# A change to a kernel

A Trainium2 kernel in raw Bass. Each change is traced through the code before it is run; then its result is given, and at the end why.

## The inputs

From the reference program:

~~~python
kernel_name = 'mk_vit_tower_cls_d1_tok_img768_r4_6a9a7d'
~~~

The reference program's inputs, by name, type and shape:

~~~text
x: float32 [32, 3, 84, 84]
cls_tok: float32 [1, 1, 192]
L0_tok_W: float32 [192, 3, 16, 16]
L0_tok_b: float32 [192]
L0_attn_W_attn: float32 [192, 576]
L0_attn_b_attn: float32 [576]
L0_attn_W_proj: float32 [192, 192]
L0_attn_b_proj: float32 [192]
L0_ffn_norm1_w: float32 [192]
L0_ffn_w_qkv: float32 [192, 1152]
L0_ffn_w_out: float32 [768, 192]
L0_ffn_norm2_w: float32 [192]
L0_ffn_w_router: float32 [192, 16]
L0_ffn_w_gate_up: float32 [16, 192, 768]
L0_ffn_w_down: float32 [16, 384, 192]
~~~

## The kernel

This version passes the check below. Parts that the changes do not touch are left out, as marked.

~~~python
from contextlib import ExitStack
import numpy as np
import concourse.bass as bass
from concourse import mybir
F32 = mybir.dt.float32
I32 = mybir.dt.int32
U32 = mybir.dt.uint32
ALU = mybir.AluOpType
ACT = mybir.ActivationFunctionType
AX = mybir.AxisListType
IMAGES, CH, SIDE, PATCH = 32, 3, 84, 16
GRID = SIDE // PATCH
S = GRID * GRID + 1
D = 192
C = 96
PK = CH * PATCH * PATCH // 128
IPT = 4
TILES = IMAGES // IPT
GT = 2
GROUPS = TILES // GT
GI = GT * IPT
CT = GI * S
H1, HD1 = 12, 16
HC = C // HD1
G, R, HD2 = 3, 4, 64
# ... lines 26 to 29 left out
PADS = (32 - S) * IPT * TILES
# ... lines 31 to 47 left out
for _name, _w in (("pos", D), ("who", 128), ("eye", 128), ("neghalf", 2 * GT), ("number", TILES), ("spare", TABLE_TILES),
                  ("mask1", S), ("head_of_row", HC),
                  ("group_of_row", G), ("turn", 4 * S), ("before", 128), ("ones", 128),
# ... lines 51 to 56 left out
_F = {}
_n = 0
for _name, _w in (("bcls", D), ("wpatch", PK * D), ("wqkv1", 2 * 3 * D), ("wproj", 2 * D), ("small", 16),
                  ("bprow", D), ("wqk2", 2 * 5 * 2 * C), ("wv2", 2 * D), ("wout", 6 * D), ("wr", 2 * E),
                  ("w2row", D)):
    _F[_name] = (_n, _w)
    _n += _w
NFRONT = _n
# ... lines 65 to 68 left out
def build_tower(nc, xp, fw, cst, wgu, wdn, moe_in, slots, resid, parts, out):
    ctx = ExitStack()
    with ctx:
        def sb(name, shape, dt=F32):
            return ctx.enter_context(nc.sbuf_tensor(name, shape, dt))
        def sem(name):
            return ctx.enter_context(nc.semaphore(name))
        big = sb("experts", [128, GU0 + E * 3 * FF])
        front = sb("front", [128, NFRONT])
# ... lines 78 to 80 left out
        probs2 = sb("probs2", [104, GT * G * IPT * 32])
        by_key = sb("probs2_by_key", [128, G * GT * IPT * R * S])
        attended2 = sb("attended2", [128, (R + 2) * GT * 128])
# ... lines 84 to 97 left out
        ps = [ctx.enter_context(nc.psum_tensor(f"bank{i}", [128, 512], F32)) for i in range(8)]
        def const(name, rows=128):
            a, w = _C[name]
            return ct[0:rows, a:a + w]
        def fview(name, rows=128):
            a, w = _F[name]
            return front[0:rows, a:a + w]
        eye, mask1 = const("eye"), const("mask1")
        wpatch = fview("wpatch").rearrange("p (k n) -> p k n", k=PK)
        wqkv1 = fview("wqkv1", C).rearrange("p (c n) -> p c n", c=2)
        wproj = fview("wproj", C).rearrange("p (c n) -> p c n", c=2)
# ... lines 109 to 118 left out
        at = [arena0]
        def carve(n, rows=128):
# ... lines 121 to 123 left out
            return big[0:rows, a:a + n]
# ... lines 125 to 133 left out
        def stage_a(g, s, values):
# ... lines 135 to 140 left out
            w.q1_all = carve(2 * GT * 128).rearrange("p (c n) -> p c n", c=2)
            w.q1 = w.q1_all[0:C]
            w.k1 = carve(2 * CT, C).rearrange("p (c i k) -> p c i k", c=2, k=S)
            w.kbd_all = carve(2 * GI * HC * S).rearrange("p (c i h k) -> p c i h k", c=2, i=GI, h=HC)
            w.kbd = w.kbd_all[0:C]
            w.vbd = (carve(GI * D) if values is None else values[:, 0:GI * D])\
                .rearrange("p (t i g r d) -> p t i g r d", t=GT, i=IPT, g=G, r=4)
            w.scp = carve(NR * 32)
            w.s3 = w.scp.rearrange("p (h k) -> p h k", k=32)[:, :, 0:S]
            w.pT = carve(G * GT * 128)
            return w
        def stage_b(g, s, probs, keyed, attended):
            w = of_group(g, s)
            w.fTb = carve(2 * GT * 128, C)
            w.qr_all = carve(2 * R * CT).rearrange("p (e i r q) -> p e i r q", e=2, i=GI, r=R)
            w.qr = w.qr_all[0:C]
            w.tmp = carve(2 * 4 * CT, C).rearrange("p (b m e i q) -> p b m e i q", b=2, m=2, e=2, q=S)
            w.kr = carve(2 * CT, C).rearrange("p (e i k) -> p e i k", e=2, k=S)
            w.kbd2_all = carve(2 * GI * G * S).rearrange("p (e i g k) -> p e i g k", e=2, i=GI, g=G)
            w.kbd2 = w.kbd2_all[0:C]
            w.v2 = tokens()
# ... lines 162 to 168 stand in the diff
            return w
        xt_flat = xt[:, :, :].rearrange("p b n -> p (b n)")
        def patches(n):
            if n in (2, 3):
                return attended2[:, (n - 2) * PK * 128:(n - 1) * PK * 128]
            return xt[:, n % 2, :]
        set0 = set1 = at[0]
        A = [stage_a(g, 0, None) for g in range(1, GROUPS)]
        set1 = at[0]
        A = [stage_a(0, 1, by_key[:, :])] + A
        B = [stage_b(g, 1, probs2[:, :], by_key[:, :], attended2[:, :]) for g in range(GROUPS - 1)]
        B += [stage_b(3, 0, None, front[:, _F["wpatch"][0]:_F["small"][0]], xt_flat)]
        assert at[0] <= set1
        at = [0]
        def over(n, rows=128):
            a = at[0]
            at[0] += n
            assert at[0] <= NFRONT
            return front[0:rows, a:a + n]
        xy = over(STEPS * D)
        at = [0]
        def under(n, rows=128):
            a = at[0]
            at[0] += n
            assert at[0] <= G * GT * IPT * R * S
            return by_key[0:rows, a:a + n]
# ... lines 195 to 199 left out
        at = [0]
# ... lines 201 to 217 left out
        at = [0]
        def wide(n, rows=128):
# ... lines 220 to 222 left out
            return xt_flat[0:rows, a:a + n]
# ... lines 224 to 241 left out
        pads_set, fill_set, filled = sem("pads_set"), sem("fill_set"), sem("filled")
# ... lines 243 to 250 left out
        zt_done, zt_ready = sem("zt_done"), sem("zt_ready")
        k_done, q_done, k_ready, q_ready = sem("k_done"), sem("q_done"), sem("k_ready"), sem("q_ready")
        v_done, v_a = sem("v_done"), sem("v_a")
        kbd_ready = sem("kbd_ready")
        s_done = [sem("s_done_a"), sem("s_done_b")]
        mask_a, mask_b = sem("mask_a"), sem("mask_b")
        max_ready = [sem("max_ready_a"), sem("max_ready_b")]
        sub_ready = [sem("sub_ready_a"), sem("sub_ready_b")]
        exp_ready = [sem("exp_ready_a"), sem("exp_ready_b")]
        sum_ready = [sem("sum_ready_a"), sem("sum_ready_b")]
        rc_ready = [sem("rc_ready_a"), sem("rc_ready_b")]
        pt_done, pt_ready = sem("pt_done"), sem("pt_ready")
        o_done, o_ready = sem("o_done"), sem("o_ready")
        ot_done, ot_ready = sem("ot_done"), sem("ot_ready")
        proj_done, h1_ready = sem("proj_done"), sem("h1_ready")
        sq_ready = sem("sq_ready")
        u_ready = [sem("u_ready_a"), sem("u_ready_b")]
        ut_done, ut_ready = sem("ut_done"), sem("ut_ready")
        v2_done, v2_ready = sem("v2_done"), sem("v2_ready")
        eo_done = sem("eo_done")
# ... lines 271 to 277 stand in the diff
        hsum_ready = sem("hsum_ready")
        tokens_out = [sem("tokens_out0"), sem("tokens_out1")]
        mt_done, mt_ready = sem("mt_done"), sem("mt_ready")
        lg_done, lg_ready = sem("lg_done"), sem("lg_ready")
        r_dve, gap_ready, eg_ready = sem("r_dve"), sem("gap_ready"), sem("eg_ready")
        ohs_ready, ranks_done, ranks_read = sem("ohs_ready"), sem("ranks_done"), sem("ranks_read")
        gates_set, idx_ready, eid_ready = sem("gates_set"), sem("idx_ready"), sem("eid_ready")
        scattered, res_out = sem("scattered"), sem("res_out")
        known_in = [sem(f"known_in{n}") for n in range(len(KNOWN))]
        extra_in = [sem(f"extra_in{n}") for n in range(LISTED)]
        entry_in = [known_in[n] for n, (a, b) in enumerate(KNOWN) for _ in range(a, b)] + extra_in
        gathered = sem("gathered")
        xtr_done, xT_ready = sem("xtr_done"), sem("xT_ready")
        gate_done, up_done, sg_ready, hT_ready = sem("gate_done"), sem("up_done"), sem("sg_ready"), sem("hT_ready")
        hh_ready, htr_done = sem("hh_ready"), sem("htr_done")
        y_done, y_ready = sem("y_done"), sem("y_ready")
        NF = FF // 128
        def parts_of(j):
            return NF * min(j, E) + max(j - E, 0)
        gate_banks, up_banks = [ps[n] for n in (0, 1, 3)], [ps[n] for n in (2, 4, 7)]
        zeros_out = sem("zeros_out")
        y_out, flat_in = sem("y_out"), sem("flat_in")
        piece_in = [sem(f"piece_in{n}") for n in range(PIECES)]
        piece_sum, piece_ready, stored = sem("piece_sum"), sem("piece_ready"), sem("stored")
        block = ctx.enter_context(nc.Block())
        def tiles_used(eng):
            return eng.value_load(ei[0:1, 3 * LISTED:3 * LISTED + 1], min_val=E, max_val=STEPS)
        def load_late(eng, n):
            a = (E - LATE + n) * 3 * D
            eng.dma_start(big[:, a:a + 3 * D], wdn[:, a:a + 3 * D]).then_inc(late_in[n], 16)
            a = (LATE - 1 - n) * 3 * FF
            eng.dma_start(big[:, GU0 + a:GU0 + a + 3 * FF], wgu[:, a:a + 3 * FF]).then_inc(late_in[n], 16)
        def spread_values(copy, w, images, done):
            for i in images:
                for r in range(4):
                    last = copy(w.vbd[32 * r:32 * r + 32, :, i, :, r, :],
                                w.ps[0][32 * i:32 * i + 32, 0:GT * D]
                                .rearrange("p (t g r d) -> p t g r d", t=GT, g=G, r=4)[:, :, :, r, :])
            last.then_inc(done, 1)
        def stages(a_phases, b_phases):
            phases = {"A": a_phases, "B": b_phases}
            for (stage, g), (other, other_g) in zip(LEAD, FOLLOW):
                for n in range(1, PHASES + 1):
                    turn = [(stage, g), (other, other_g)]
                    if stage == "B" and other == "A" and n == A_FIRST:
                        turn.reverse()
                    for what, group in turn:
                        phases[what][n - 1](group)
        def nothing(g):
            pass
        def piece(n):
            return slice(n * (FLAT // PIECES), (n + 1) * (FLAT // PIECES))
        def flat(rows):
            return rows.rearrange("a n -> (a n)").rearrange("(p m) -> p m", p=128)
        @block.sync
        def _(sp):
            def load_x(n):
                if n >= 4:
                    sp.wait_ge(patch_done, n - 1 if n >= 6 else n - 3)
                sp.dma_start(patches(n), xp[n]).then_inc(x_in[n % 4], 16)
            def load_front(name, last, done):
                a, b = _F[name][0], sum(_F[last])
                sp.dma_start(front[:, a:b], fw[:, a:b]).then_inc(done, 16)
            load_x(0)
            load_front("bcls", "wpatch", patch_w_in)
# ... lines 343 to 345 left out
            load_front("wqkv1", "small", attn_w_in)
            load_front("bprow", "bprow", bias_in)
            lo = (E // 2) * 3 * FF
            real_rows = moe_in[0:TOKENS, :].rearrange("(t i q) n -> i q t n", i=IPT, q=S)
            def tokens_to_dram(g):
                sp.wait_ge(u_ready[1], g * GT + GT)
                for i in range(IPT):
                    sp.dma_start(real_rows[i][:, g * GT:g * GT + GT, :],
                                 B[g].u[32 * i:32 * i + S, :, :]).then_inc(tokens_out[g % 2], 16)
            for g in range(GROUPS):
# ... lines 356 to 376 left out
            for g in range(1, GROUPS):
                tokens_to_dram(g)
            dst = resid.rearrange("(t i q) n -> i q t n", i=IPT, q=S)
            sp.wait_ge(hsum_ready, GROUPS)
            for i in range(IPT):
# ... lines 382 to 393 left out
            sp.wait_ge(res_out, 16 * IPT)
            sp.dma_start(flat_h, flat(resid)).then_inc(flat_in, 16)
            sp.wait_ge(hsum_ready, GROUPS)
            sp.wait_ge(lg_ready, GROUPS)
# ... lines 398 to 404 left out
            for n in range(PIECES):
                cols = piece(n)
                sp.dma_start(halves[0][:, cols], flat(parts[0:TOKENS, :])[:, cols]).then_inc(piece_in[n], 16)
            for n in range(0, PIECES, 2):
                sp.wait_ge(piece_ready, n + 1)
                sp.dma_start(flat(out)[:, piece(n)], halves[0][:, piece(n)]).then_inc(stored, 16)
            sp.wait_ge(stored, 16 * PIECES)
        @block.gpsimd
        def _(pool):
            pool.memset(zeros[:, :], 0.0).then_inc(fill_set, 1)
            pool.memset(empty[:, :, :], 0.0).then_inc(fill_set, 1)
            for g in range(2):
                pool.memset(A[g].vbd, 0.0).then_inc(pads_a, 1)
                pool.memset(A[g].scp.rearrange("p (h k) -> p h k", k=32)[:, :, S:32], 0.0).then_inc(pads_a, 1)
            pool.wait_ge(first_in, 16)
            pool.wait_ge(fill_set, 2)
            pool.tensor_copy(empty[:, :, 1].bitcast(I32), const("spare")).then_inc(fill_set, 1)
            pool.iota(empty[:, :, 2].bitcast(I32), [[1, TABLE_TILES]], base=TOPK * TOKENS,
                      channel_multiplier=TABLE_TILES).then_inc(fill_set, 1)
            for k in range(TOPK):
# ... lines 425 to 433 stand in the diff
                pool.tensor_tensor(rs[s][:, 0:cols], ve[s][:, 0:cols], const("neghalf")[:, 0:cols], ALU.pow)\
                    .then_inc(rs_ready[n], 1)
            def a1(g):
                w = A[g]
                rstd(g, 0)
            def a2(g):
                w = A[g]
                if g == 0:
                    pool.wait_ge(bias_in, 16)
                pool.wait_ge(z_ready[0], g + 1)
                pool.tensor_tensor(w.h, w.h, bprow.unsqueeze(1).to_broadcast([128, GT, D]), ALU.add).then_inc(hb_ready, 1)
            def a3(g):
                if g == 1:
# ... lines 447 to 465 stand in the diff
            def b1(g):
                w = B[g]
# ... lines 468 to 475 stand in the diff
                    pool.wait_ge(rope_mul, g * 5 + (n + 1))
                    to = w.kr if n == 0 else w.qr[:, :, :, n - 1, :]
                    pool.tensor_tensor(to, w.tmp[:, n % 2, :, 0], w.tmp[:, n % 2, :, 1], ALU.add).then_inc(rope_add, 1)
                    if n == 0 and g < 2:
                        pool.wait_ge(rope_add, g * 5 + 1)
                        for e in range(2):
                            last = pool.tensor_tensor(
                                w.kbd2[:, e], w.kr[:, e].unsqueeze(2).to_broadcast([C, GI, G, S]),
                                const("group_of_row", C).unsqueeze(1).unsqueeze(3).to_broadcast([C, GI, G, S]),
                                ALU.mult)
                        last.then_inc(kbd2_ready, 1)
            def b6(g):
                w = B[g]
                rstd(g, 3)
                pool.wait_ge(x2_ready, g * 2 + 2)
                pool.tensor_tensor(hsum[:, bass.ds(g * GT, GT), :], w.hB, w.zB, ALU.add).then_inc(hsum_ready, 1)
            def scatter(q, rows):
                pool.wait_ge(filled, 16)
                pool.wait_ge(fill_set, 4 + 2 * TOPK)
                pool.wait_ge(gates_set, TOPK * (q + 1))
                pool.wait_ge(idx_ready, q + 1)
                for n in rows:
# ... lines 498 to 504 stand in the diff
                phase(3)
            scatter(0, range(3))
            b6(2)
            scatter(0, range(3, 5))
            b6(3)
            scatter(0, range(5, TOPK * RT))
            pool.wait_ge(pv2_done, 9)
            pool.memset(xT[:, 128:384], 0.0).then_inc(x_zeros, 1)
            scatter(1, range(TOPK * RT))
            pool.wait_ge(tokens_out[0], 2 * 16 * IPT)
            pool.wait_ge(tokens_out[1], 2 * 16 * IPT)
            pool.wait_ge(zeros_out, 16)
            def gather(j):
                pool.wait_ge(entry_in[j], 16)
                pool.indirect_dma_start(xy[:, j * D:j * D + D], None, moe_in,
                                        bass.IndirectOffsetOnAxis(entry[:, j * 3 + 1:j * 3 + 2].bitcast(I32), 0)
                                        ).then_inc(gathered, 16)
            def scatter_y(j):
                pool.wait_ge(y_ready, j + 1)
                pool.indirect_dma_start(parts, bass.IndirectOffsetOnAxis(entry[:, j * 3 + 2:j * 3 + 3].bitcast(I32), 0),
                                        xy[:, j * D:j * D + D], None).then_inc(y_out, 16)
            def gather_ahead(j):
                pool.wait_ge(gathered, j * 16)
                gather(j)
            gather(0)
            for j in range(1, AHEAD):
                gather_ahead(j)
            pool.wait_ge(eid_ready, 1)
            used = tiles_used(pool)
            for j in range(E):
                scatter_y(j)
# ... lines 536 to 547 left out
        def _(act):
# ... lines 549 to 552 left out
            for g in range(2):
                act.activation(A[g].q1_all[C:128].rearrange("p c (i q) -> p (c i) q", q=32),
                               eye[C:128, C:128].unsqueeze(1).to_broadcast([32, 2 * GI, 32]), ACT.Copy)
                act.activation(A[g].kbd_all[C:128].rearrange("p c i h k -> p (c i h) k"),
                               mask1[C:128].unsqueeze(1).to_broadcast([32, 2 * GI * HC, S]), ACT.Copy).then_inc(mask_a, 1)
            def mask_rows(w):
                act.activation(w.qr_all[C:C + S, 0].rearrange("p i r q -> p (i r) q"),
                               eye[C:C + S, C:C + S].unsqueeze(1).to_broadcast([S, GI * R, S]), ACT.Copy)
                act.activation(w.kbd2_all[C:C + S, 0].rearrange("p i g k -> p (i g) k"),
                               mask1[C:C + S].unsqueeze(1).to_broadcast([S, GI * G, S]), ACT.Copy).then_inc(mask_b, 1)
            def a2(g):
                w = A[g]
                act.wait_ge(zt_done, g + 1)
                act.activation(w.fTa, w.ps[1][0:C, :], ACT.Copy).then_inc(zt_ready, 1)
            def copy_values(w, images):
                spread_values(lambda to, src: act.activation(to, src, ACT.Copy), w, images, v_a)
            def a3(g):
# ... lines 570 to 573 left out
                for c in range(2):
                    act.activation(w.k1[:, c].rearrange("p i k -> p (i k)"), w.ps[2][0:C, CT * c:CT * c + CT],
                                   ACT.Identity, bias=small[:, 2 + c:3 + c]).then_inc(k_ready, 1)
                act.wait_ge(q_done, g + 1)
# ... lines 578 to 585 left out
            def a4(g):
# ... lines 587 to 589 left out
            def a5(g):
                w = A[g]
                act.wait_ge(pt_done, g * 2 + 1)
                act.activation(w.pT[:, 0:512], w.ps[3][:, :], ACT.Copy).then_inc(pt_ready, 1)
                act.wait_ge(pt_done, g * 2 + 2)
                act.activation(w.pT[:, 512:768], w.ps[0][:, 0:256], ACT.Copy).then_inc(pt_ready, 1)
# ... lines 596 to 599 left out
                    act.activation(w.fTa[:, 256 * c:256 * c + 256], w.ps[2][0:C, 256 * c:256 * c + 256], ACT.Identity,
                                   bias=small[:, 4 + c:5 + c]).then_inc(ot_ready, 1)
            def b1(g):
                w = B[g]
                act.wait_ge(ut_done, g + 1)
                for c in range(2):
                    act.activation(w.fTb[:, 256 * c:256 * c + 256], w.ps[0][0:C, 256 * c:256 * c + 256], ACT.Identity,
                                   scale=small[:, 6 + c:7 + c]).then_inc(ut_ready, 1)
                if g in (0, 3):
                    mask_rows(w)
            def b2(g):
                w = B[g]
                act.wait_ge(v2_done, g + 1)
                act.activation(w.v2.rearrange("p t n -> p (t n)"), w.ps[1][:, 0:GT * D], ACT.Copy).then_inc(v2_ready, 1)
            def b3(g):
                w = B[g]
                act.wait_ge(sub_ready[1], g + 1)
                act.activation(w.sc[0:104, :], w.sc[0:104, :], ACT.Exp, scale=HD2 ** -0.5).then_inc(exp_ready[1], 1)
                if g < 2:
                    copy_values(A[g + 2], (2, 3))
            def b4(g):
# ... lines 621 to 631 stand in the diff
                act.activation(w.ot2a[:, :, 0, :].rearrange("p r (i q) -> p r i q", i=IPT)[:, :, :, 0:S],
                               w.ps[0][:, 0:IPT * R * S].rearrange("p (i r q) -> p r i q", i=IPT, r=R),
                               ACT.Copy).then_inc(ot2_a, 1)
                act.wait_ge(pv2_done, g * 3 + 3)
                for t in range(GT):
                    last = act.activation(w.ot2b[:, :, t, :].rearrange("p r (i q) -> p r i q", i=IPT)[:, :, :, 0:S],
                                          w.ps[2][:, CT * t:CT * t + CT].rearrange("p (i r q) -> p r i q", i=IPT, r=2),
                                          ACT.Copy)
                last.then_inc(ot2_a, 1)
            def b6(g):
                w = B[g]
                for t in range(GT):
                    act.wait_ge(x2_ready, g * 2 + (t + 1))
                    act.activation(w.u[:, t, :], w.zB[:, t, :], ACT.Square,
                                   accum_out=ms[:, t:t + 1]).then_inc(sq_ready, 1)
            def b7(g):
                w = B[g]
                act.wait_ge(mt_done, g + 1)
                act.activation(w.fTb, w.ps[1][0:C, :], ACT.Copy).then_inc(mt_ready, 1)
            def gate_exp(q):
                act.wait_ge(gap_ready, q + 1)
                act.activation(eg[:, :], gap[:, :], ACT.Exp).then_inc(eg_ready, 1)
            def copy_ranks(q):
                act.wait_ge(ranks_done, q + 1)
                act.activation(ranks[:, :], ps[5][:, RANKS:], ACT.Copy).then_inc(ranks_read, 1)
            def keys(g):
                w = B[g]
                act.wait_ge(rope_add, g * 5 + 1)
                for n in range(G):
                    last = act.activation(w.kbd2[:, :, :, n, :], w.kr, ACT.Identity,
                                          scale=const("group_of_row", C)[:, n:n + 1])
                last.then_inc(kbd2_ready, 1)
            stages([nothing, a2, a3, a4, a5, nothing, a7, nothing], [b1, b2, b3, b4, b5, b6, b7, nothing])
# ... lines 665 to 684 left out
            act.wait_ge(lg_ready, GROUPS)
            act.wait_ge(hsum_ready, GROUPS)
            act.wait_ge(tokens_out[0], 2 * 16 * IPT)
            act.wait_ge(tokens_out[1], 2 * 16 * IPT)
# ... lines 689 to 692 left out
            def copy_x(j):
                act.wait_ge(xtr_done, j + 1)
                act.activation(xT[:, 0:128], ps[6][:, 0:128], ACT.Copy)
                for half in range(2):
                    last = act.activation(xT[64 * half:64 * half + 64, 128 + 128 * half:256 + 128 * half],
                                          ps[6][0:64, 128:256], ACT.Copy)
# ... lines 699 to 706 left out
            def copy_h(j):
                act.wait_ge(htr_done, j - E + 1)
                act.activation(hT[j % 2], ps[4][:, 0:FF], ACT.Copy).then_inc(hT_ready, 1)
# ... lines 710 to 731 left out
        def _(dve):
# ... lines 733 to 752 left out
            def softmax(g, n, w, rows):
                s3 = w.s3
                banks = [w.ps[(1 if n == 0 else 0) + t][0:rows, 0:12 * S].rearrange("p (h k) -> p h k", h=12)
                         for t in range(GT)]
                for t in range(GT):
                    dve.wait_ge(s_done[n], g * GT + (t + 1))
                    dve.tensor_reduce(mx[w.s][0:rows, 12 * t:12 * t + 12], banks[t], AX.X, ALU.max)\
                       .then_inc(max_ready[n], 1)
                for t in range(GT):
                    dve.wait_ge(max_ready[n], g * GT + (t + 1))
                    last = dve.tensor_tensor(s3[:, 12 * t:12 * t + 12, :], banks[t],
                                             mx[w.s][0:rows, 12 * t:12 * t + 12].unsqueeze(2).to_broadcast([rows, 12, S]),
                                             ALU.subtract)
                last.then_inc(sub_ready[n], 1)
            def row_sums(g, n, w, rows):
                s3 = w.s3
                dve.wait_ge(exp_ready[n], g + 1)
                dve.tensor_reduce(sm[w.s][0:rows, :], s3, AX.X, ALU.add).then_inc(sum_ready[n], 1)
                dve.wait_ge(sum_ready[n], g + 1)
                dve.reciprocal(rc[w.s][0:rows, :], sm[w.s][0:rows, :]).then_inc(rc_ready[n], 1)
# ... lines 773 to 783 left out
            def a1(g):
# ... lines 785 to 791 left out
            def a3(g):
# ... lines 793 to 801 left out
            def a4(g):
# ... lines 803 to 809 left out
            def a6(g):
                w = A[g]
                dve.wait_ge(o_done, g + 1)
                dve.tensor_tensor(w.o1.rearrange("p t (h d) -> p (t h) d", h=H1),
                                  w.ps[1][:, 0:GT * D].rearrange("p (h d) -> p h d", d=HD1),
                                  rc[w.s][:, :].unsqueeze(2).to_broadcast([128, NR, HD1]), ALU.mult).then_inc(o_ready, 1)
            def a8(g):
# ... lines 817 to 824 left out
                if g >= 2:
                    dve.wait_ge(tokens_out[g % 2], 16 * IPT)
# ... lines 827 to 829 left out
            def b2(g):
                w = B[g]
                for n in range(5):
# ... lines 833 to 835 left out
                    eo = w.ps[(2, 3, 0)[n % 3]][0:C, 0:2 * CT].rearrange("p (e i q) -> p e i q", e=2, i=GI)
                    turn = const("turn", C).rearrange("p (m e q) -> p m e q", m=2, e=2)
                    for m in range(2):
                        last = dve.tensor_tensor(w.tmp[:, n % 2, m], eo,
                                                 turn[:, m].unsqueeze(2).to_broadcast([C, 2, GI, S]), ALU.mult)
                    last.then_inc(rope_mul, 1)
            def b3(g):
                softmax(g, 1, B[g], 104)
                weigh(g)
            def weigh(g):
                w = B[g]
                row_sums(g, 1, w, 104)
                dve.wait_ge(pads_set, 1 if B[g].s else 2)
                for t in range(GT):
                    last = dve.tensor_tensor(
                        w.p2[:, t, :, :, 0:S],
                        w.sc[0:104, t * 12 * S:(t + 1) * 12 * S].rearrange("p (i g k) -> p g i k", i=IPT, g=G),
                        rc[w.s][0:104, 12 * t:12 * t + 12].rearrange("p (i g) -> p g i", i=IPT).unsqueeze(3)
                        .to_broadcast([104, G, IPT, S]), ALU.mult)
                last.then_inc(p2_ready, 1)
            def b4(g):
                w = B[g]
# ... lines 858 to 867 stand in the diff
                dve.tensor_copy(w.ot2a[:, :, 1, :].rearrange("p r (i q) -> p r i q", i=IPT)[:, :, :, 0:S],
                                w.ps[1][:, 0:IPT * R * S].rearrange("p (i r q) -> p r i q", i=IPT, r=R)).then_inc(ot2_d, 1)
            def b6(g):
                w = B[g]
                for t in range(GT):
                    dve.wait_ge(wo_done, g * GT + (t + 1))
                    dve.tensor_tensor(w.zB[:, t, :], w.ps[(3, 0)[t]][:, 0:D], w.zB[:, t, :], ALU.add).then_inc(x2_ready, 1)
                dve.wait_ge(sq_ready, g * GT + GT)
                dve.tensor_scalar(ve[1][:, :], ms[:, :], 1.0 / D, RMS_EPS, ALU.mult, ALU.add).then_inc(ve_ready[3], 1)
                dve.wait_ge(rs_ready[3], g + 1)
                for t in range(GT):
                    dve.scalar_tensor_tensor(w.u[:, t, :], w.zB[:, t, :], rs[1][:, t:t + 1], w2row,
                                             ALU.mult, ALU.mult).then_inc(u_ready[1], 1)
            def b8(g):
                w = B[g]
                dve.wait_ge(lg_done, g + 1)
                dve.tensor_copy(lg[:, bass.ds(g * (GT * E), GT * E)], w.ps[2][:, 0:GT * E]).then_inc(lg_ready, 1)
            done = [0]
            def then(ins):
                done[0] += 1
                ins.then_inc(r_dve, 1)
                dve.wait_ge(r_dve, done[0])
            def choose(q):
                ts = range(RT * q, RT * q + RT)
                tiles = slice(RT * q, RT * q + RT)
# ... lines 893 to 907 left out
            def place(q):
                tiles = slice(RT * q, RT * q + RT)
# ... lines 910 to 929 left out
            stages([a1, nothing, a3, a4, a5, a6, nothing, a8], [nothing, b2, b3, b4, b5, b6, nothing, b8])
# ... lines 931 to 1005 left out
        def _(pe):
            mm = pe.matmul
# ... lines 1008 to 1017 left out
            def keep_busy(bank, count):
                for _ in range(count):
                    mm(bank[:, 0:96], eye, eye[:, 0:96], start=True, stop=True)
            def patch(g, t):
# ... lines 1022 to 1026 left out
                for k in range(PK):
                    last = mm(bank[:, D * t:D * t + D], patches(n)[:, 128 * k:128 * k + 128], wpatch[:, k, :],
                              start=(k == 0), stop=(k == PK - 1))
                last.then_inc(patch_done, 1)
            def a1(g):
# ... lines 1032 to 1034 left out
            def a2(g):
# ... lines 1036 to 1040 left out
            def a3(g):
# ... lines 1042 to 1045 left out
                for c in range(2):
                    for k in range(2):
                        last = mm(w.ps[2][0:C, CT * c:CT * c + CT], wqkv1[:, k, D + C * c:D + C * c + C], real(w.fTa, k),
                                  start=(k == 0), stop=(k == 1))
                last.then_inc(k_done, 1)
                for t in range(GT):
                    for k in range(2):
                        last = mm(w.ps[0][:, D * t:D * t + D], w.fTa[:, 256 * k + 128 * t:256 * k + 128 * t + 128],
                                  wqkv1[:, k, 2 * D:3 * D], start=(k == 0), stop=(k == 1))
# ... lines 1055 to 1057 left out
                for c in range(2):
                    for k in range(2):
                        last = mm(w.ps[3][0:C, 256 * c:256 * c + 256], wqkv1[:, k, C * c:C * c + C],
                                  w.fTa[:, 256 * k:256 * k + 256], start=(k == 0), stop=(k == 1))
                last.then_inc(q_done, 1)
            def a4(g):
# ... lines 1064 to 1069 left out
                for t in range(GT):
                    for i in range(IPT):
                        for c in range(2):
                            last = mm(w.ps[1 + t][32 * i:32 * i + 32, HC * S * c:HC * S * (c + 1)],
                                      w.q1_all[:, c, 128 * t + 32 * i:128 * t + 32 * i + 32],
                                      w.kbd_all[:, c, IPT * t + i].rearrange("p h k -> p (h k)"), start=True, stop=True,
                                      tile_position=(0, 32 * i))
                    last.then_inc(s_done[0], 1)
            def a5(g):
# ... lines 1079 to 1085 left out
                for n in range(G):
# ... lines 1087 to 1092 left out
            def a6(g):
                w = A[g]
                pe.wait_ge(pt_ready, g * 2 + 2)
                for t in range(GT):
                    for i in range(IPT):
                        for n in range(G):
                            a = 256 * n + 128 * t + 32 * i
                            last = mm(w.ps[1][32 * i:32 * i + 32, D * t + 64 * n:D * t + 64 * n + 64], w.pT[:, a:a + 32],
                                      w.vbd[:, t, i, n].rearrange("p r d -> p (r d)"), start=True, stop=True,
                                      tile_position=(0, 32 * i))
                last.then_inc(o_done, 1)
# ... lines 1104 to 1107 left out
            def a8(g):
                w = A[g]
                pe.wait_ge(ot_ready, g * 2 + 2)
                for t in range(GT):
                    for k in range(2):
                        last = mm(w.ps[3][:, D * t:D * t + D], w.fTa[:, 256 * k + 128 * t:256 * k + 128 * t + 128],
                                  wproj[:, k, :], start=(k == 0), stop=(k == 1))
# ... lines 1115 to 1120 left out
            def b2(g):
# ... lines 1122 to 1124 left out
                for t in range(GT):
                    for k in range(2):
                        last = mm(w.ps[1][:, D * t:D * t + D], w.fTb[:, 256 * k + 128 * t:256 * k + 128 * t + 128],
# ... lines 1128 to 1131 left out
                for n in range(5):
                    if n >= 3:
                        pe.wait_ge(rope_mul, g * 5 + (n - 2))
                    for e in range(2):
                        for k in range(2):
                            last = mm(w.ps[(2, 3, 0)[n % 3]][0:C, CT * e:CT * e + CT], wqk2[:, k, (n + 4) % 5, e, :],
                                      real(w.fTb, k), start=(k == 0), stop=(k == 1))
                    last.then_inc(eo_done, 1)
            def b3(g):
# ... lines 1141 to 1147 left out
                for t in range(GT):
                    for i in range(IPT):
                        for e in range(2):
                            last = mm(w.ps[t][0:104, G * S * i:G * S * (i + 1)],
                                      w.qr_all[0:(C + S, C)[e], e, IPT * t + i].rearrange("p r q -> p (r q)"),
                                      w.kbd2_all[0:(C + S, C)[e], e, IPT * t + i].rearrange("p g k -> p (g k)"),
                                      start=(e == 0), stop=(e == 1))
                    last.then_inc(s_done[1], 1)
            def b4(g):
                w = B[g]
                if g == 0:
                    for t in range(GT):
                        patch(3, t)
                else:
                    keep_busy(w.ps[3], (0, 14, 4, 0)[g])
                pe.wait_ge(p2_ready, g + 1)
                for n in range(G):
                    for t in range(GT):
                        a = (n % 2) * GT * 104 + 104 * t
                        last = pe.transpose(w.ps[(2, 2, 3)[n]][:, a:a + 104], w.p2[:, t, n].rearrange("p i k -> p (i k)"),
                                            eye[0:104, 0:104])
                    if n:
# ... lines 1170 to 1188 stand in the diff
                pe.wait_ge(ot2_a, g * 2 + 2)
                pe.wait_ge(ot2_d, g + 1)
                for t in tiles:
                    for k in range(6):
                        last = mm(w.ps[(3, 0)[t]][:, 0:D], w.ot2a[:, k, t, :] if k < R else w.ot2b[:, k - R, t, :],
                                  wout[:, k, :], start=(k == 0), stop=(k == 5))
                    last.then_inc(wo_done, 1)
            def b7(g):
                w = B[g]
                keep_busy(w.ps[1], (7, 7, 0, 8)[g])
                turned(w.ps[1], w.u, lambda t: (u_ready[1], g * GT + t + 1)).then_inc(mt_done, 1)
            def b8(g):
                w = B[g]
                pe.wait_ge(mt_ready, g + 1)
                for t in range(GT):
                    for k in range(2):
                        last = mm(w.ps[2][:, E * t:E * t + E], w.fTb[:, 256 * k + 128 * t:256 * k + 128 * t + 128],
                                  wr[:, k, :], start=(k == 0), stop=(k == 1))
                last.then_inc(lg_done, 1)
            pe.wait_ge(first_in, 16)
            pe.wait_ge(patch_w_in, 16)
            mm(ps[0][:, 0:D], const("who", 2), bcls, start=True, stop=True).then_inc(base_done, 1)
            pe.wait_ge(base_ready, 1)
            def ranks(q):
                if q:
                    keep_busy(ps[5], 8)
                pe.wait_ge(ohs_ready, q + 1)
                if q == 0:
                    pe.wait_ge(v2_ready, 3)
                flat = ohs[:, :, :].rearrange("p t e -> p (t e)")
                mm(ps[5][:, RANKS:RANKS + RT * E], const("before"), flat, start=True, stop=True)
                mm(ps[5][:, RANKS + RT * E:RANKS + 2 * RT * E], const("ones"), flat,
                   start=True, stop=True).then_inc(ranks_done, 1)
            stages([a1, a2, a3, a4, a5, a6, a7, a8], [b1, b2, b3, b4, b5, b6, b7, b8])
# ... lines 1223 to 1248 left out
            def gate_and_up(j):
                banks = (gate_banks, up_banks)
                a = GU0 + (E - 1 - j) * 3 * FF
                for c in range(NF):
                    for half in range(2):
                        rows = slice(64 * half, 64 * half + 64)
                        mm(banks[half][c][:, 0:128], big[rows, a + 2 * FF + 128 * c:a + 2 * FF + 128 * c + 128],
                           xT[rows, 128 + 128 * half:256 + 128 * half],
                           start=True, stop=False, tile_position=(64 * half, 0))
                for half, done in enumerate((gate_done, up_done)):
                    for c in range(NF):
                        b = a + FF * half + 128 * c
                        mm(banks[half][c][:, 0:128], big[:, b:b + 128], xT[:, 0:128], start=False, stop=True)\
                            .then_inc(done, 1)
            def gate_and_up_wide(e):
                for half, done in enumerate((gate_done, up_done)):
                    mm(ps[2 * half][:, 0:FF], xT[:, 128 + 128 * half:256 + 128 * half],
                       big[:, bass.ds(e * (3 * FF) + (GU0 + 2 * FF), FF)], start=True, stop=False)
                    mm(ps[2 * half][:, 0:FF], xT[:, 0:128], big[:, bass.ds(e * (3 * FF) + (GU0 + FF * half), FF)],
# ... lines 1268 to 1273 left out
            def down(j, e):
# ... lines 1275 to 1277 left out
                for k in range(NF):
                    w = big[:, j * 3 * D + D * k:j * 3 * D + D * k + D] if j < E else big[:, bass.ds(e * (3 * D) + D * k, D)]
                    last = mm(ps[5][:, 0:D], hT[j % 2][:, 128 * k:128 * k + 128], w, start=(k == 0), stop=(k == NF - 1))
# ... lines 1281 to 1316 left out
def table_of_constants():
# ... lines 1318 to 1320 left out
        at, w = _C[name]
        t[:a.shape[0], at:at + w] = a.reshape(a.shape[0], w)
    row = np.arange(128)
# ... lines 1324 to 1329 left out
    for b in range(IPT):
# ... lines 1331 to 1335 left out
    put("group_of_row", row[:C, None] // J == np.arange(G))
# ... lines 1337 to 1355 left out
    put("number", np.arange(TILES)[None, :] * IPT * S + ((row // 32) * S + np.minimum(q, S - 1))[:, None])
    put("spare", TOKENS + np.arange(128 * TABLE_TILES).reshape(128, TABLE_TILES) % 128)
    return t
def kernel(x, cls_tok, L0_tok_W, L0_tok_b, L0_attn_W_attn, L0_attn_b_attn, L0_attn_W_proj, L0_attn_b_proj,
# ... lines 1360 to 1370 left out
    def put(name, a):
        at, w = _F[name]
# ... lines 1373 to 1375 left out
    put("wpatch", chunks(f(L0_tok_W).reshape(D, -1).T, PK))
    put("wqkv1", chunks(f(L0_attn_W_attn), 2))
    put("wproj", chunks(f(L0_attn_W_proj), 2))
    wq = f(L0_ffn_w_qkv)
    q = wq[:, :G * R * HD2].reshape(D, G, R, J, 2).transpose(0, 2, 4, 1, 3)
    k = wq[:, G * R * HD2:G * (R + 1) * HD2].reshape(D, G, J, 2).transpose(0, 3, 1, 2)[:, None]
    put("wqk2", chunks(np.concatenate([q, k], 1).reshape(D, -1), 2))
    put("wv2", chunks(wq[:, G * (R + 1) * HD2:], 2))
    wo = f(L0_ffn_w_out).reshape(G * R, HD2, D)
    put("wout", np.stack([wo[[r, R + r]].reshape(128, D) for r in range(R)]
# ... lines 1386 to 1389 left out
    at = _F["small"][0]
    fw[:C, at:at + 8] = cols
    at = _F["bcls"][0]
# ... lines 1393 to 1411 left out
~~~

## The check

Each version is built for the chip and then run in the instruction-level simulator with its race detector on. The run must end, and the outputs must be finite and agree with the reference within bounds. A version can fail by a data race, a semaphore race, a deadlock, NaN or inf, wrong values, a read of memory that it has not written, or a refusal by the build. The simulator fills memory that was never written with NaN and refuses most reads of bytes that still belong to an earlier tile. The race detector takes semaphore waits and drains, with what follows from them, as order. Queue order serves between TensorE's matmuls and transposes, except in the row-tile case below; on another engine it does not order a compute instruction's write after an earlier compute instruction's read, whatever the distance. It also counts as data races, when nothing orders them, two engines on one PSUM bank and 32-partition quadrant, reads included; two matmuls from different row tiles of one tiling mode into one bank and quadrant; and two Pool instructions in which different Q7 cores both read or both write the same 16 partitions, the cores being counted from each operand's start partition. A wait on an engine's compute instruction covers its earlier compute instructions. Most reads of SBUF or PSUM bytes last written under another tensor's name are refused, padding included.

## Change 1, to the kernel above

~~~diff
--- before.py
+++ after.py
@@ -162,7 +162,8 @@
             w.sc = carve(NR * S)
             w.s3 = w.sc[0:104, :].rearrange("p (h k) -> p h k", k=S)
             w.p2 = (carve(GT * G * IPT * 32, 104) if probs is None else probs[0:104, :]).rearrange("p (t g i k) -> p t g i k", t=GT, g=G, i=IPT)
-            w.pbd = keyed[:, 0:G * GT * CT * 2].rearrange("p (g t i n) -> p g t i n", g=G, t=GT, i=IPT)
+            w.pk = keyed[:, 0:G * GT * R * S]
+            w.by_key = w.pk.rearrange("p (g t n) -> p g t n", g=G, t=GT)
             n = GT * 128
             w.ot2a = attended[:, 0:R * n].rearrange("p (r t n) -> p r t n", r=R, t=GT)
             w.ot2b = attended[:, R * n:(R + 2) * n].rearrange("p (r t n) -> p r t n", r=2, t=GT)
@@ -271,7 +272,7 @@
         rope_mul, rope_add = sem("rope_mul"), sem("rope_add")
         kbd2_ready = sem("kbd2_ready")
         p2_ready = sem("p2_ready")
-        pt2_done, pbd_a, pbd_d = sem("pt2_done"), sem("pbd_a"), sem("pbd_d")
+        pt2_done, pk_a, pk_d = sem("pt2_done"), sem("pk_a"), sem("pk_d")
         pv2_done = sem("pv2_done")
         ot2_a, ot2_d = sem("ot2_a"), sem("ot2_d")
         wo_done, x2_ready = sem("wo_done"), sem("x2_ready")
@@ -425,9 +426,6 @@
                 pool.tensor_copy(pay[:, k, :, 1].bitcast(I32), const("number")).then_inc(fill_set, 1)
                 pool.tensor_scalar(pay[:, k, :, 2].bitcast(I32), const("number"), float(k * TOKENS), None, ALU.add)\
                     .then_inc(fill_set, 1)
-            begin = _F["wpatch"][0]
-            ends = (_F["wqkv1"][0], _F["wproj"][0], begin + G * GT * CT * 2)
-            late_pads = [front[:, a:b] for a, b in zip((begin,) + ends[:2], ends)]
             def rstd(g, n):
                 s, cols = ((0, GT), (0, 2 * GT), None, (1, GT))[n]
                 pool.wait_ge(ve_ready[n], g + 1)
@@ -447,19 +445,12 @@
                     pool.memset(B[0].p2[:, :, :, :, S:32], 0.0)
                     pool.wait_ge(patch_done, 4)
                     pool.memset(B[0].ot2a, 0.0)
-                    pool.memset(B[0].ot2b, 0.0)
+                    pool.memset(B[0].ot2b, 0.0).then_inc(pads_set, 1)
             def a4(g):
                 if g == 3:
                     pool.wait_ge(patch_done, TILES)
                     pool.memset(B[3].ot2a, 0.0)
                     pool.memset(B[3].ot2b, 0.0)
-                    pool.memset(late_pads[0], 0.0)
-                    pool.wait_ge(q_done, GROUPS)
-                    pool.memset(late_pads[1], 0.0)
-            def a6(g):
-                if g == 0:
-                    pool.wait_ge(o_done, 1)
-                    pool.memset(B[0].pbd, 0.0).then_inc(pads_set, 1)
             def a8(g):
                 w = A[g]
                 rstd(g, 1)
@@ -468,8 +459,7 @@
                 if B[g].s == 0:
                     pool.wait_ge(proj_done, GROUPS)
                     pool.wait_ge(z_ready[1], GROUPS)
-                    pool.memset(B[g].p2[:, :, :, :, S:32], 0.0)
-                    pool.memset(late_pads[2], 0.0).then_inc(pads_set, 1)
+                    pool.memset(B[g].p2[:, :, :, :, S:32], 0.0).then_inc(pads_set, 1)
             def b2(g):
                 w = B[g]
                 for n in range(5):
@@ -498,7 +488,7 @@
                     t, k = q * RT + n // TOPK, n % TOPK
                     pool.indirect_dma_start(slots, bass.IndirectOffsetOnAxis(sidx[:, k, t:t + 1], 0),
                                             pay[:, k, t, :], None).then_inc(scattered, 16)
-            stages([a1, a2, a3, a4, nothing, a6, nothing, a8],
+            stages([a1, a2, a3, a4, nothing, nothing, nothing, a8],
                    [b1, b2, nothing, nothing, nothing, b6, nothing, nothing])
             for phase in (b1, b2):
                 phase(2)
@@ -621,11 +611,7 @@
                 w = B[g]
                 act.wait_ge(pads_set, 1 if B[g].s else 2)
                 act.wait_ge(pt2_done, g * 2 + 1)
-                for i in range(IPT):
-                    rows = slice(32 * i, 32 * i + 32)
-                    last = act.activation(w.pbd[rows, 0:2, :, i, :].rearrange("p g t n -> p (g t) n"),
-                                          w.ps[2][rows, 0:4 * 104].rearrange("p (a n) -> p a n", a=4), ACT.Copy)
-                last.then_inc(pbd_a, 1)
+                act.activation(w.pk[:, 0:4 * 104], w.ps[2][:, 0:4 * 104], ACT.Copy).then_inc(pk_a, 1)
             def b5(g):
                 w = B[g]
                 act.wait_ge(pv2_done, g * 3 + 1)
@@ -858,10 +844,7 @@
                 if g == 0:
                     embed(3)
                 dve.wait_ge(pt2_done, g * 2 + 2)
-                for i in range(IPT):
-                    rows = slice(32 * i, 32 * i + 32)
-                    last = dve.tensor_copy(w.pbd[rows, 2, :, i, :], w.ps[3][rows, 0:2 * 104].rearrange("p (a n) -> p a n", a=2))
-                last.then_inc(pbd_d, 1)
+                dve.tensor_copy(w.pk[:, 4 * 104:6 * 104], w.ps[3][:, 0:2 * 104]).then_inc(pk_d, 1)
             def b5(g):
                 w = B[g]
                 dve.wait_ge(pv2_done, g * 3 + 2)
@@ -1170,19 +1153,23 @@
                         last.then_inc(pt2_done, 1)
             def b5(g):
                 w = B[g]
-                pe.wait_ge(pbd_a, g + 1)
-                pe.wait_ge(pbd_d, g + 1)
+                pe.wait_ge(pk_a, g + 1)
                 for t in range(GT):
                     for n in range(2):
-                        last = mm(w.ps[t][64 * n:64 * n + 64, 0:IPT * R * S], w.v2[:, t, 64 * n:64 * n + 64],
-                                  w.pbd[:, n, t].rearrange("p i n -> p (i n)"), start=True, stop=True,
-                                  tile_position=(0, 64 * n))
+                        for i in range(IPT):
+                            rows = slice(32 * i, 32 * i + 32)
+                            last = mm(w.ps[t][64 * n:64 * n + 64, R * S * i:R * S * (i + 1)], w.v2[rows, t, 64 * n:64 * n + 64],
+                                      w.by_key[rows, n, t], start=True, stop=True, tile_position=(32 * i, 64 * n))
                     last.then_inc(pv2_done, 1)
+                pe.wait_ge(pk_d, g + 1)
                 for t in range(GT):
                     for odd in range(2):
-                        last = mm(w.ps[2][64 * odd:64 * odd + 64, CT * t:CT * t + CT], w.v2[:, t, 128:192],
-                                  w.pbd[:, 2, t].rearrange("p i (r o q) -> p i r o q", r=2, o=2)[:, :, :, odd, :],
-                                  start=True, stop=True, tile_position=(0, 64 * odd))
+                        for i in range(IPT):
+                            rows = slice(32 * i, 32 * i + 32)
+                            a = CT * t + 2 * S * i
+                            last = mm(w.ps[2][64 * odd:64 * odd + 64, a:a + 2 * S], w.v2[rows, t, 128:192],
+                                      w.by_key[rows, 2, t].rearrange("p (r o q) -> p r o q", r=2, o=2)[:, :, odd, :],
+                                      start=True, stop=True, tile_position=(32 * i, 64 * odd))
                 last.then_inc(pv2_done, 1)
             def b6(g, tiles=range(GT)):
                 w = B[g]
~~~

### Trace

1. Hunks in order.
- `stage_b`: `w.pbd` becomes `w.pk`, 3·2·4·26 = 624 columns of `keyed`, and `w.by_key` [p, g, t, 104].
- Semaphores `pbd_a`/`pbd_d` become `pk_a`/`pk_d`.
- Pool loses `late_pads` (front).
- Pool `a3` now increments `pads_set` after the `ot2b` memset.
- `a4(3)` loses two memsets and the `q_done` wait, and `a6(0)` is gone with its `o_done` wait.
- `b1` for set 0 raises `pads_set` after the `p2` memset.
- The Pool `stages` list loses `a6`.
- ACT `b4` becomes one copy of 416 columns from bank 2.
- DVE `b4` becomes one copy of 208 columns from bank 3.
- PE `b5` splits each matmul into four 32-row ones at `tile_position=(32 * i, 64 * n)` or `(32 * i, 64 * odd)`, and waits `pk_d` later.

2. Is `w.pk` in bounds and fully written before use? CT = 8·26 = 208 and `keyed[:, 0:624]`. For groups 0 to 2 `keyed` is `by_key` with 3·2·4·4·26 = 2496 columns. For group 3 it is front from `wpatch` to `small`, starting with 1152 columns of `wpatch`. ACT writes columns 0 to 415 on 128 partitions and DVE writes 416 to 623. Together that is 624 columns with no hole, so the removed zero fills are not needed for coverage.

3. Are the source columns in PSUM written? The transposes take `w.p2[:, t, n]` as [104, 4·32] and give [128, 104] at `a = (n % 2) * 208 + 104 * t`. For n=0, a is 0 and 104 in bank 2. For n=1, a is 208 and 312 in bank 2. For n=2, a is 0 and 104 in bank 3. All 128 partitions are written. The order g, t, n of `w.by_key` matches: (0,0) at 0, (0,1) at 104, (1,0) at 208, (2,0) at 416.

4. Do the pad keys still carry zeros? Rows 26 to 31 of each 32 block come from `p2[..., S:32]`. Pool sets these by `pool.memset(B[0].p2[:, :, :, :, S:32], 0.0)` in `a3(1)`, covered by the later `pads_set` increment, and for group 3 in `b1`. DVE waits `pads_set` in `weigh` before writing `p2`, and the transposes follow `p2_ready`. The values are finite and zero.

5. Does `pads_set` still reach its counts? `a3(1)` gives 1. `b1` runs for all groups, but `if B[g].s == 0` holds only for group 3, giving 2. Waits are `1 if B[g].s else 2`. Nothing is left waiting on an absent increment, and no remaining Pool line needs `a6`.

6. What order did the removed `o_done` wait give? `A[0].vbd` lives in `by_key`, read by PE in `a6(0)`. ACT writes `B[0].pk` into it after `act.wait_ge(pt2_done, g * 2 + 1)`. That transpose is later on PE than `a6(0)` in the pipeline. Matmuls and transposes complete in program order, and a wait on one of them covers the earlier ones, so this write-after-read is ordered. DVE `b4` has the same cover by `pt2_done`. For group 3, the pipeline has run the last `patch` and its reads of `wpatch` long before the `pt2_done` of group 3; 624 is below 1152, so `wqkv1` is not touched.

7. Does moving `pk_d` later expose anything? The first half of `b5` reads groups n=0,1 from columns 0 to 415, all written by ACT. It writes banks `w.ps[0]` and `w.ps[1]`. DVE may still read `w.ps[3]`, a different bank. The second half reads columns 416 on, after `pe.wait_ge(pk_d, g + 1)`, and writes bank 2, whose ACT read ended before `pk_a`. These pairs close.

8. Are the operands of the new matmuls aligned? At i=1, n=0, t=0: stationary `w.v2[32:64, 0, 0:64]`, moving `w.by_key[32:64, 0, 0]`, 104 columns, output `w.ps[0][0:64, 104:208]`. Input partitions start at 32 and the output at 0, agreeing with `(32, 0)`. At i=3, n=1: rows 96 to 127, output partitions 64 to 127, columns 312 to 415, position (96, 64). Start partitions 0/32/64/96 are legal row positions. The tile is 32 rows by 64 columns; non-square tiles appear already in `gate_and_up` (64 by 128) and `a4` (128 by 32). No refusal shows.

9. What does the arithmetic give? The block-diagonal product of image i used only rows 32i to 32i+31, as does the new one. Second half: `a = 208t + 52i`, 52 columns from (r, q) with `odd` fixed, so layout (i, r, q) matches the ACT reader in `b5`. Each matmul has `start=True, stop=True` on disjoint columns, and a later start clears only bits, so earlier data survives. Values would be right if the writes were ordered.

10. Are those writes ordered among themselves? For t=0, n=0 the loop issues positions (0,0), (32,0), (64,0), (96,0), one directly after another. Outputs are `w.ps[0][0:64]` columns 0:104, 104:208, 208:312, 312:416: one bank, quadrants 0 and 1 each time. The four have one tile shape and four different row tiles. The Trainium skill's PSUM page says different row tiles may not access one bank at the same time, that software must synchronise them, and that disjoint columns do not help. Queue order is excepted across row tiles in this check. No wait stands between i=0 and i=1; the only `then_inc` follows the whole t.

11. Do the others repeat it? For n=1 quadrants 2 and 3 of bank 0 get the same four row tiles. t=1 repeats it in bank 1. The `odd` loop repeats it in bank 2, at columns 0:52, 52:104, 104:156, 156:208 for t=0. By contrast `gate_and_up` puts its two halves in different banks through `banks[half][c]`. The old code used row position 0 only, with K=128.

12. Weighing. Coverage, padding, semaphore counts and reuse of `by_key` and `front` all close. The row-tile conflict in `b5(0)` is present on every schedule, between adjacent instructions, and comes before any value comparison. A build refusal of the 32 by 64 tile is only a small remaining risk. The forecast is a data race: two matmuls of different row tiles into one PSUM bank and quadrant, first in bank 0 for group 0.

Verdict before the run: it fails with a data race (chance of passing: 4 in 100).

### Result

The version failed with a data race.

~~~text
PsumBankConflict: PSUM bank conflict (core 0): PE WRITE(bank4) and the earlier PE WRITE(bank4) both use PSUM bank 4, partitions 0-31, and nothing orders them: the earlier instruction is PE instruction #303 and engine PE is only synchronized with PE instructions through #284. PSUM collision: two Tensor Engine matmuls from different row tiles (stationary operands at SBUF partitions 0 and 32, tiling mode 32x64) write the same PSUM bank quadrant (partitions 0-63 and 0-63) without ordering. The PE array runs different row tiles of one tiling mode concurrently; on trn2 this is NRT error 1004 (PSUM_COLLISION) at 4 or more fp32 columns per matmul and silently wrong sums at 1-2 columns.
Prior Instruction I-2787 :  PE Matmult wait:S[pk_a]>=1 out=[dt.float32@bank4_set:[[512, 64], [1, 104]]] in=[dt.float32@probs2_by_key_set:[[2496, 32], [1, 104]], dt.float32@experts_set+20192:[[30720, 32], [1, 64]]] start_tensor_calc=True stop_tensor_calc=True tile_size=(32, 64) tile_position=(0, 0) 
Current Instruction I-2788 :  PE Matmult out=[dt.float32@bank4_set+104:[[512, 64], [1, 104]]] in=[dt.float32@probs2_by_key_set+79872:[[2496, 32], [1, 104]], dt.float32@experts_set+1003232:[[30720, 32], [1, 64]]] start_tensor_calc=True stop_tensor_calc=True tile_size=(32, 64) tile_position=(32, 0) 
~~~

## Trying a fix

Step 10 found this fault: I-2787 and I-2788 are its positions (0, 0) and (32, 0), in bank4, here `w.ps[0]`. Step 11's repeats need the same cure. PE must wait on its own matmuls between row tiles; four banks would force the ACT and DVE readers apart.

~~~diff
--- before.py
+++ after.py
@@ -274,5 +274,5 @@
         p2_ready = sem("p2_ready")
         pt2_done, pk_a, pk_d = sem("pt2_done"), sem("pk_a"), sem("pk_d")
-        pv2_done = sem("pv2_done")
+        pv2_done, row_done = sem("pv2_done"), sem("row_done")
         ot2_a, ot2_d = sem("ot2_a"), sem("ot2_d")
         wo_done, x2_ready = sem("wo_done"), sem("x2_ready")
@@ -1155,21 +1155,30 @@
                 w = B[g]
                 pe.wait_ge(pk_a, g + 1)
-                for t in range(GT):
-                    for n in range(2):
-                        for i in range(IPT):
-                            rows = slice(32 * i, 32 * i + 32)
+                steps = g * 2 * (IPT - 1)
+                for i in range(IPT):
+                    rows = slice(32 * i, 32 * i + 32)
+                    if i:
+                        pe.wait_ge(row_done, steps + i)
+                    for t in range(GT):
+                        for n in range(2):
                             last = mm(w.ps[t][64 * n:64 * n + 64, R * S * i:R * S * (i + 1)], w.v2[rows, t, 64 * n:64 * n + 64],
                                       w.by_key[rows, n, t], start=True, stop=True, tile_position=(32 * i, 64 * n))
-                    last.then_inc(pv2_done, 1)
+                        if i == IPT - 1:
+                            last.then_inc(pv2_done, 1)
+                    if i < IPT - 1:
+                        last.then_inc(row_done, 1)
                 pe.wait_ge(pk_d, g + 1)
-                for t in range(GT):
-                    for odd in range(2):
-                        for i in range(IPT):
-                            rows = slice(32 * i, 32 * i + 32)
-                            a = CT * t + 2 * S * i
+                steps += IPT - 1
+                for i in range(IPT):
+                    rows = slice(32 * i, 32 * i + 32)
+                    if i:
+                        pe.wait_ge(row_done, steps + i)
+                    for t in range(GT):
+                        a = CT * t + 2 * S * i
+                        for odd in range(2):
                             last = mm(w.ps[2][64 * odd:64 * odd + 64, a:a + 2 * S], w.v2[rows, t, 128:192],
                                       w.by_key[rows, 2, t].rearrange("p (r o q) -> p r o q", r=2, o=2)[:, :, odd, :],
                                       start=True, stop=True, tile_position=(32 * i, 64 * odd))
-                last.then_inc(pv2_done, 1)
+                    last.then_inc(pv2_done if i == IPT - 1 else row_done, 1)
             def b6(g, tiles=range(GT)):
                 w = B[g]
~~~

Each image now finishes before the next row tile starts in its bank, in both halves of `b5`. `row_done` rises 3 per half, 6 per group, and each rise is waited for; `pv2_done` keeps its 3 per group. Between groups the `ot2_a` and `ot2_d` waits order the banks. The risks are one more semaphore and a fault that the first one hid, such as a lost order from the removed Pool waits. Passing is likely. Chance of passing: 84 in 100.

The patched version passed the check.

The run confirms the patch as a whole for the checker; it was not run on a chip. It cures the fault: row tiles of one bank now take turns, and both halves of `b5` are mended. The late `pk_d` wait stays. The `row_done` counts and the order between groups need `b5` to run once per group, in group order; the calls rest on left-out lines, and the pass bears this out for the checker. Given up are the overlap of different row tiles and most of that between ACT's read of `w.ps[0]` and the t=1 matmuls. "PE must wait" is too strong: one bank per row tile would also do.

## Why change 1 failed

The rule stands in the message, and the Trainium skill's PSUM page has it too: matmuls from different row tiles may not access one bank at the same time, and software must order them. Disjoint columns do not lift it. Before the change each product took all 128 rows at row position 0, so queue order served.

A chip meets this fault too: the page gives error 1004 at 4 or more fp32 columns per matmul, and these have 104 and 52.

The trace in hindsight. The forecast was right, by the real cause. Step 10 decided it.

The trace numbers banks by their index in `w.ps`. Step 12's "first in bank 0 for group 0" is therefore `w.ps[0]`, which the message calls `bank4`.

Step 6 places the transposes of `b4(0)` after `a6(0)`, and group 3 after the last `patch`. Both rest on left-out lines: the first on the values of `LEAD` and `FOLLOW`, the second on the calls of group 3's `b4` after `stages`. The patched version keeps `w.pk` and the `pads_set` counts and leaves the removed fills out, so its pass settles those doubts for the checker. It also settles step 12's doubt about the build: the 32 by 64 tile builds.

To carry over. When matmuls of one tiling mode use different row tiles, as when a K=128 matmul is split into 32-row pieces, check that no two row tiles write the same PSUM bank and quadrant unordered, even at disjoint columns; TensorE queue order does not cover that pair.
